# A change to a kernel

A Trainium2 kernel in raw Bass. Each change is traced through the code before it is run; then its result is given, and at the end why.

## The inputs

From the reference program:

~~~python
kernel_name = 'mk_adaln_attn_ffn_d2_seqx_r8_e5ac83'
~~~

The reference program's inputs, by name, type and shape:

~~~text
x: float32 [8, 128, 512]
itok_B_1_14: int32 [8]
itok_B_3_7: int32 [8]
itok_B_9_3973: int32 [8]
itok_Bx16_0_63: int32 [8, 16]
itok_B_207_1644: int32 [8]
L0_cond_weight: float32 [16, 512, 512]
L0_attn_Wq: float32 [512, 512]
L0_attn_Wk: float32 [512, 512]
L0_attn_Wv: float32 [512, 512]
L0_attn_Wo: float32 [512, 512]
L0_cond2_A: float32 [8, 512, 16]
L0_cond2_B: float32 [8, 16, 512]
L0_ffn_A_w: float32 [512, 512]
L0_ffn_B_w: float32 [512, 512]
L0_ffn_Wq_w: float32 [16, 512]
L0_ffn_keys: float32 [64, 16]
L1_cond_conv_w: float32 [1, 1, 5]
L1_attn_w_qkv: float32 [512, 6144]
L1_attn_w_o: float32 [4096, 512]
L1_cond2_Wq: float32 [4096, 512]
L1_cond2_Wk: float32 [1024, 512]
L1_cond2_Wv: float32 [1024, 512]
L1_cond2_Wo: float32 [512, 4096]
L1_cond2_q_norm_w: float32 [128]
L1_cond2_k_norm_w: float32 [128]
L1_cond2_k_cache: float32 [64, 32, 8, 128]
L1_cond2_v_cache: float32 [64, 32, 8, 128]
L1_ffn_gamma: float32 [512]
L1_ffn_beta: float32 [512]
L1_ffn_w1: float32 [512, 512]
L1_ffn_b1: float32 [512]
L1_ffn_w3: float32 [512, 512]
L1_ffn_b3: float32 [512]
~~~

## The kernel

This version passes the check below. Parts that the changes do not touch are left out, as marked.

~~~python
from contextlib import ExitStack
import numpy as np
import concourse.bass as bass
from concourse import mybir
ALU = mybir.AluOpType
ACT = mybir.ActivationFunctionType
AX = mybir.AxisListType.X
F32 = mybir.dt.float32
F32R = mybir.dt.float32r
BF16 = mybir.dt.bfloat16
I32 = mybir.dt.int32
P = 128
B = 8
D = 512
KT = D // P
# ... lines 16 to 21 left out
G, GH, HD = 8, 4, 128
ITEMS = G * B
# ... lines 24 to 28 left out
CHUNKS = CACHED // P
# ... lines 30 to 32 left out
MAGIC = 12582912.0
TWO_PI_HI, TWO_PI_MID, TWO_PI_LO = 6.28125, 0.0019354820251464844, -1.7484556025237907e-07
EPS_RMS, EPS_LN = 1e-6, 1e-5
# ... lines 36 to 52 left out
    inv = (1.0 / 10000.0 ** (np.arange(0, HD0, 2, dtype=np.float32) / HD0)).astype(np.float32)
# ... lines 54 to 69 left out
    root = np.sqrt(np.maximum(rel, 0).astype(np.float32))
    bias = slopes[None, :, None] * root[:, None, :]
    return np.where(rel[:, None, :] >= 0, bias, -NEG).astype(np.float32).reshape(P, G * GH * P)
class Chain:
    def __init__(self, eng, sem, n=0):
        self.eng, self.sem, self.n = eng, sem, n
    def at(self, n):
        self.n = n
    def mark(self, ins):
        ins.then_inc(self.sem, 1)
        self.n = self.n + 1
        return self.n
    def link(self, ins, after=None):
        n = self.mark(ins)
        self.eng.wait_ge(self.sem, n)
        if after:
            after(self.eng)
def wait(eng, sem, n):
    if not isinstance(n, int) or n > 0:
        eng.wait_ge(sem, n)
def pick(ap, i, n=1):
    return ap[:, bass.ds(i, n), :].rearrange("p a b -> p (a b)")
def heads(ap, n):
    return ap.rearrange("p (h d) -> p h d", h=n)
def build(nc, T):
    ctx = ExitStack()
    with ctx:
        def sb(name, shape, dt=F32):
            return ctx.enter_context(nc.sbuf_tensor(name, shape, dt))
        def sem(name):
            return ctx.enter_context(nc.semaphore(name))
        PS = ctx.enter_context(nc.psum_tensor("PS", [P, 8, 512], F32))
        def bank(k, n=512, a=0):
            return PS[:, k, a:a + n]
        consts = sb("consts", [P, NKEPT])
        x_res = sb("x_res", [P, B, D])
        identb = sb("identb", [P, P], BF16)
# ... lines 107 to 113 left out
        halves = sb("pool_constants", [P, 24])
# ... lines 115 to 117 left out
        rows = sb("rows", [P, G, B, CHUNKS], I32)
# ... lines 119 to 122 left out
        first, second, third = ExitStack(), ExitStack(), ExitStack()
        with first:
            def sb1(name, shape, dt=F32):
                return first.enter_context(nc.sbuf_tensor(name, shape, dt))
            arena = sb1("arena", [P, 30560])
        with second:
            def sb2(name, shape, dt=F32):
                return second.enter_context(nc.sbuf_tensor(name, shape, dt))
# ... lines 131 to 146 left out
        with third:
            def sb3(name, shape, dt=F32):
                return third.enter_context(nc.sbuf_tensor(name, shape, dt))
# ... lines 150 to 155 left out
        ident = cst["ident"]
        def area(a, n):
            return arena[:, a:a + n]
# ... lines 159 to 211 left out
        s_dve0, s_msk = sem("dve_chain"), sem("layer0_masks")
# ... lines 213 to 222 left out
        counted = {"dve": 0, "pool": 0}
# ... lines 224 to 547 left out
            def normalise(b, j):
                n = QUADS * b + j
                dve.wait_ge(s_pr, n + 1)
                ch.link(dve.reciprocal(rinv[:, j % 4, :], rsum[:, j % 4, :]))
                dve.tensor_tensor(heads(prob[:, j % 4, :], 4), heads(prob[:, j % 4, :], 4),
                                  rinv[:, j % 4, :].unsqueeze(2).broadcast_to([P, 4, P]), ALU.mult).then_inc(s_pn, 1)
# ... lines 554 to 721 left out
        def act_layer0(act, gate, hi_of_gated, hi_of_weights1, hi_of_out_weights1, kv_copies1, q_head_copy, kT_copy1):
# ... lines 723 to 782 left out
            def cycle(b):
                more, after = b + 1 < B, b + 2 < B
# ... lines 785 to 883 left out
        a1_g, a1_xT, a1_xh, a1_xl = sem("a1_x_gated"), sem("a1_x_transposed"), sem("a1_x_hi"), sem("a1_x_lo")
# ... lines 885 to 897 left out
        acc2 = bigbuf.rearrange("p (b n) -> p b n", b=B)
        s_setup, s_row0, s_rope = sem("paged_inputs"), sem("cache_rows0"), sem("rope_tables")
        s_alibi = sem("alibi_loaded")
        s_chp = sem("pool_chain")
# ... lines 902 to 917 left out
        def pool_tables(pool):
# ... lines 919 to 933 left out
            for w in range(2):
# ... lines 935 to 937 left out
                src = angle0
                for part in (TWO_PI_HI, TWO_PI_MID, TWO_PI_LO):
                    ch.link(pool.tensor_scalar(part_a, aturn, -part, None, ALU.mult))
                    ch.link(pool.tensor_tensor(angle[:, w, :], part_a, src, ALU.add))
                    src = angle[:, w, :]
# ... lines 943 to 975 left out
        a2_q, a2_kv, a2_kcT = sem("a2_q"), sem("a2_kv"), sem("a2_cached_k_transposed")
# ... lines 977 to 980 left out
        a2_kch, a2_kcl = sem("a2_cached_k_hi"), sem("a2_cached_k_lo")
        a2_qT, a2_qTh, a2_qTl = sem("a2_q_transposed"), sem("a2_qT_hi"), sem("a2_qT_lo")
        a2_kT, a2_kTh, a2_kTl = sem("a2_k_transposed"), sem("a2_kT_hi"), sem("a2_kT_lo")
        a2_sc, a2_max, a2_ex = sem("a2_scores"), sem("a2_max"), sem("a2_exp")
# ... lines 985 to 987 left out
        a2_oh, a2_ol, a2_out, a2_acc = sem("a2_oT_hi"), sem("a2_oT_lo"), sem("a2_out"), sem("a2_added")
# ... lines 989 to 991 left out
        def pool_masks(pool):
            pool.wait_ge(a1_xT, B)
            for b in range(B):
                pool.tensor_scalar(keymask[:, b, 0:CACHED], cst["iota"], clen[:, b:b + 1], -NEG,
# ... lines 996 to 1006 stand in the diff
            for g in range(G):
                wait(sp, a1_wl, QPARTS * g)
                sp.dma_start(stage_qkv.rearrange("p t n -> p (t n)"),
                             T["wqkv1"][g, :, :, :].rearrange("p t n -> p (t n)")).then_inc(a1_w, 16)
                wait(sp, a1_wol, GH * g)
                sp.dma_start(stage_out.rearrange("p h n -> p (h n)"),
                             T["wo1"][g, :, :, :].rearrange("p h n -> p (h n)")).then_inc(a1_wo, 16)
# ... lines 1014 to 1019 stand in the diff
                wait(sp, a2_wl, QPARTS * g)
                sp.dma_start(stage_qkv.rearrange("p t n -> p (t n)"),
                             T["wqkv2"][g, :, :, :].rearrange("p t n -> p (t n)")).then_inc(a2_w, 16)
                wait(sp, a2_wol, GH * g)
# ... lines 1024 to 1032 stand in the diff
            return n // GH, n % GH
        X_BANK = 7, 6, 4, 5, 4, 6, 6, 7
# ... lines 1035 to 1037 left out
        def pe_attentions(pe):
# ... lines 1039 to 1051 left out
            def project_q_head(n, ks=range(KT)):
                u, r = unit_of(n)
                g, half = u // 2, u % 2
# ... lines 1055 to 1105 left out
            def project_out1(i):
                last = i == ITEMS - 1
# ... lines 1108 to 1119 left out
            def step1(i):
# ... lines 1121 to 1127 left out
                    turn_x(i - FROM_X)
                if i >= 1:
# ... lines 1130 to 1135 stand in the diff
                elif i == ITEMS - 3:
                    project_q(0, (0,))
# ... lines 1138 to 1155 left out
                elif i < 3:
                    project_q_head(2 * i + 3)
                elif n < ITEMS:
                    project_q_head(n, (3,))
                elif i == ITEMS - 3:
# ... lines 1161 to 1166 stand in the diff
                    pe.wait_ge(a1_ol, b + FROM_X)
                else:
                    wait(pe, a2_ol, b + FROM_X - ITEMS)
                    pe.wait_ge(a1_ol, ITEMS)
                for t in range(KT):
                    mm = pe.transpose(bank(6, P, t * P), x_res[:, b, t * P:(t + 1) * P], ident)
# ... lines 1173 to 1217 left out
            def scores(i):
# ... lines 1219 to 1221 left out
                for h in range(GH):
                    if h == 0:
                        wait(pe, a2_acc, i - 1)
                        if i == 0:
                            pe.wait_ge(a1_max, ITEMS)
                    if h == 2 and i == 0:
                        pe.wait_ge(a1_pTl, ITEMS)
# ... lines 1229 to 1234 stand in the diff
                        for c in range(2):
                            pe.matmul(bank(SCORE_BANK[h] + half, HALF), qT2[0][:, h, :],
                                      kT2[c][:, half * HALF:(half + 1) * HALF], start=(c == 0), stop=False)
                    for half in range(2):
                        mm = pe.matmul(bank(SCORE_BANK[h] + half, HALF), qT2[1][:, h, :],
                                       kT2[0][:, half * HALF:(half + 1) * HALF], start=False, stop=True)
# ... lines 1241 to 1269 left out
            def project_out(i):
                pe.wait_ge(a2_ol, i + 1)
                pe.wait_ge(a2_wol, GH * (i // B + 1))
                wait(pe, a2_acc, i)
                if i + 1 < ITEMS:
                    pe.wait_ge(a2_max, 4 * (i + 1) + 4)
                for h in range(GH):
                    for j, (a, c) in enumerate(PARTS):
                        mm = pe.matmul(bank(0), o2[a][:, h, :], w_out[c][:, h, :],
                                       start=(h == 0 and j == 0), stop=(h == GH - 1 and j == 2))
                mm.then_inc(a2_out, 1)
            def step(i):
# ... lines 1282 to 1294 left out
                more = i + 2 < ITEMS
# ... lines 1296 to 1301 left out
                if more:
                    project_q(i + 2, (0,) if new_weights else (2,))
                weigh(i, 1)
                if i + 1 < ITEMS:
# ... lines 1306 to 1322 stand in the diff
            def lo_of_gated(b):
                dve.wait_ge(a1_xh, b + 1)
                dve.tensor_tensor(x_lo[:, :, b, :], heads(bank(X_BANK[b]), KT), x_hi[:, :, b, :],
                                  ALU.subtract).then_inc(a1_xl, 1)
# ... lines 1327 to 1358 left out
            def lo_of_o1(i):
                dve.wait_ge(a1_oh, i + 1)
                dve.tensor_tensor(o2[1][:].rearrange("p h n -> p (h n)"), bank(6),
                                  o2[0][:].rearrange("p h n -> p (h n)"), ALU.subtract).then_inc(a1_ol, 1)
            def step1(i):
                g, b = group_of(i)
# ... lines 1365 to 1370 stand in the diff
                if i == 0:
# ... lines 1372 to 1406 left out
                        lo_of_out_weights1(g, h)
# ... lines 1408 to 1413 stand in the diff
            def lo_of_weights(g, t):
                dve.wait_ge(a2_wh, QPARTS * g + t + 1)
                a, b, k = (0, GH * HD, slice(t, t + 1)) if t < KT else (GH * HD, QKV, slice(0, KT))
                dve.tensor_tensor(w_qkv[1][:, k, a:b], stage_qkv[:, k, a:b], w_qkv[0][:, k, a:b],
                                  ALU.subtract).then_inc(a2_wl, 1)
# ... lines 1419 to 1422 left out
            def rotate_q(n):
# ... lines 1424 to 1426 left out
                src, tmp = heads(bank(7), GH), heads(swapped2[:, 0:GH * P], GH)
# ... lines 1428 to 1436 left out
            def rotate_k(n):
# ... lines 1438 to 1440 left out
                k, tmp = qk2[:, GH * P:], swapped2[:, GH * P:]
# ... lines 1442 to 1477 left out
            def normalise(i, h):
                dve.wait_ge(a2_ri, 2 * i + 1)
                dve.tensor_scalar(pr2[:, h, :], pr2[:, h, :], ri2[:, h:h + 1], None, ALU.mult).then_inc(a2_nd, 1)
# ... lines 1481 to 1486 left out
            def lo_of_o(i):
                dve.wait_ge(a2_oh, i + 1)
                dve.tensor_tensor(o2[1][:].rearrange("p h n -> p (h n)"), bank(6),
                                  o2[0][:].rearrange("p h n -> p (h n)"), ALU.subtract).then_inc(a2_ol, 1)
            def add(i):
                g, b = group_of(i)
                dve.wait_ge(a2_out, i + 1)
                if g == 0:
                    dve.tensor_copy(acc2[:, b, :], bank(0)).then_inc(a2_acc, 1)
                else:
                    dve.tensor_tensor(acc2[:, b, :], bank(0), acc2[:, b, :], ALU.add).then_inc(a2_acc, 1)
            def step(i):
# ... lines 1499 to 1504 stand in the diff
                    lo_of_o(i - 1)
                reciprocals(i, (0, 1))
                normalise(i, 0)
                normalise(i, 1)
# ... lines 1509 to 1511 left out
                if more:
                    rotate_q(i + 1)
                    rotate_k(i + 1)
                if i + ITEMS - FROM_X < B:
# ... lines 1516 to 1527 stand in the diff
                if more:
# ... lines 1529 to 1538 left out
                lo_of_probs(i, 3)
# ... lines 1540 to 1548 stand in the diff
            dve.wait_ge(s_rope, 1)
# ... lines 1550 to 1558 stand in the diff
                wait(act, a1_xT, b - 1)
                act.activation(hb[:, b % 2, :], x_res[:, b, :], ACT.Copy, scale=gate8[:, b:b + 1]).then_inc(a1_g, 1)
            def hi_of_gated(b):
                act.wait_ge(a1_xT, b + 1)
                act.activation(x_hi[:, :, b, :], heads(bank(X_BANK[b]), KT), ACT.Copy).then_inc(a1_xh, 1)
# ... lines 1564 to 1593 left out
            def exps1(i):
                act.wait_ge(a1_max, i + 1)
                for h in range(GH):
                    op = act.activation(pr1(i)[:, h * P:(h + 1) * P], pr1(i)[:, h * P:(h + 1) * P], ACT.Exp,
                                        bias=nm1[:, h:h + 1], scale=-1.0, accum_out=rs1[:, h:h + 1])
# ... lines 1599 to 1606 left out
            def step1(i):
# ... lines 1608 to 1623 left out
                    hi_of_cached_k(0)
# ... lines 1625 to 1630 stand in the diff
                if i in (1, 2):
# ... lines 1632 to 1648 left out
                elif i < 3:
                    q_head_copy(2 * i + 3)
                elif i + 1 + GH < ITEMS:
                    q_head_copy(i + 1 + GH)
                if i == ITEMS - 3:
# ... lines 1654 to 1659 stand in the diff
            def hi_of_weights(g, t):
# ... lines 1661 to 1711 left out
            def normalise(i, h):
                act.wait_ge(a2_ri, 2 * i + 2)
                act.activation(pr2[:, h, :], pr2[:, h, :], ACT.Copy, scale=ri2[:, h:h + 1]).then_inc(a2_na, 1)
# ... lines 1715 to 1720 left out
            def hi_of_o(i):
                act.wait_ge(a2_pv, NC * (i + 1))
                if i:
                    act.wait_ge(a2_out, i)
                else:
                    act.wait_ge(a1_out, ITEMS)
                act.activation(o2[0][:].rearrange("p h n -> p (h n)"), bank(6), ACT.Copy).then_inc(a2_oh, 1)
            def step(i):
                g, b = group_of(i)
                more, after = i + 1 < ITEMS, i + 2 < ITEMS
# ... lines 1731 to 1736 left out
                if more:
                    k_squares(i + 1)
# ... lines 1739 to 1744 stand in the diff
                    hi_of_x(i + ITEMS - FROM_X)
                hi_of_probs(i, 0)
                hi_of_probs(i, 1)
# ... lines 1748 to 1753 stand in the diff
                    hi_of_out_weights(g, 0)
                    hi_of_out_weights(g, 1)
                hi_of_probs(i, 2)
                if more:
# ... lines 1758 to 1764 left out
                    hi_of_out_weights(g, 3)
# ... lines 1766 to 1779 stand in the diff
                g, b = group_of(n)
                wait(pool, a2_kcT, n)
                for c in range(CHUNKS):
                    pool.indirect_dma_start(out=kcache[:, c, :], out_offset=None, in_=T["kcache"],
                                            in_offset=bass.IndirectOffsetOnAxis(ap=rows[:, g, b, c:c + 1], axis=0)
# ... lines 1785 to 1792 left out
            def lo_of_cached_v(n):
                pool.wait_ge(a2_vch, n + 1)
                pool.tensor_tensor(vc2[1][:].rearrange("p c d -> p (c d)"), vcache[:].rearrange("p c d -> p (c d)"),
                                   vc2[0][:].rearrange("p c d -> p (c d)"), ALU.subtract).then_inc(a2_vcl, 1)
            def factors(n):
                pool.wait_ge(a2_sqq, n + 1)
                pool.wait_ge(a2_sqk, n + 1)
# ... lines 1800 to 1805 stand in the diff
            load_values(0)
            factors(0)
            load_keys(1)
            for i in range(ITEMS):
                lo_of_cached_v(i)
                if i + 1 < ITEMS:
                    load_values(i + 1)
# ... lines 1813 to 1990 stand in the diff
                sp.dma_start(T["out"][bass.ds(b, 1), :, :].rearrange("b s d -> s b d"),
                             x_res[:, bass.ds(b, 1), :]).then_inc(s_store, 16)
            sp.wait_ge(s_store, 16 * B)
        block = ctx.enter_context(nc.Block())
        @block.sync
# ... lines 1996 to 2021 stand in the diff
    arrays = layout({k: np.asarray(v) for k, v in inputs.items()})
    nc = bacc.Bacc("TRN2", target_bir_lowering=False, num_devices=1)
    T = {k: nc.dram_tensor(f"in_{k}", a.shape, mybir.dt.from_np(a.dtype), kind="ExternalInput").ap()
         for k, a in arrays.items()}
    T["out"] = nc.dram_tensor("out_x", (B, P, D), F32, kind="ExternalOutput").ap()
# ... lines 2027 to 2065 left out
~~~

## The check

Each version is built for the chip and then run in the instruction-level simulator with its race detector on. The run must end, and the outputs must be finite and agree with the reference within bounds. A version can fail by a data race, a semaphore race, a deadlock, NaN or inf, wrong values, a read of memory that it has not written, or a refusal by the build. The simulator fills memory that was never written with NaN and refuses most reads of bytes that still belong to an earlier tile.

## Change 1, to the kernel above

~~~diff
--- before.py
+++ after.py
@@ -996,11 +996,40 @@
                                    ALU.is_ge, ALU.mult).then_inc(a2_mask, 1)
                 pool.memset(keymask[:, b, CACHED:NKEY], 0.0).then_inc(a2_mask, 1)
         ALIBI_PART = G * GH // 2
+        UNITS_Q = 2 * KT
+        unit_rows = [area(20480 + D * s, D) for s in range(2)]
+        unit_q16 = [area(21504 + D // 2 * s, D // 2).bitcast(BF16) for s in range(2)]
+        unit_T16 = [area(22016 + D // 2 * s, D // 2).bitcast(BF16) for s in range(2)]
+        unit_step, unit_inv = area(30208, UNITS_Q), area(30208 + UNITS_Q, UNITS_Q)
+        wT_kept = nc.dram_tensor("quantised_weights", [P, 2, KT, D], BF16).ap()
+        step_kept = nc.dram_tensor("weight_steps", [UNITS_Q * P], F32).ap()
+        UNIT_ITEM = [10 + 8 * (n // 2) + 2 * (n % 2) for n in range(UNITS_Q)]
+        s_wn, s_wst = sem("quant_weights_loaded"), sem("quant_weights_kept")
+        s_qs, s_qa, s_qc = sem("row_steps"), sem("rows_scaled"), sem("rows_clamped")
+        s_hq, s_hT, s_hTc = sem("rows_quantised"), sem("quantised_transposed"), sem("quantisedT_copied")
+        s_lin, s_dr, s_act, s_gelu = sem("linear"), sem("linear1_read"), sem("gelu_input"), sem("gelu")
+        s_ev, s_dq, s_fin = sem("linear2_scaled"), sem("linear2_dequantised"), sem("sequence_done")
+        s_var, s_ln, s_fi = sem("variances"), sem("rows_normalised"), sem("quant_inputs_loaded")
+        def hbank(k, half=0):
+            return bank(k).bitcast(BF16)[:, half * D:(half + 1) * D]
         def sp_attentions(sp):
             def table(part):
                 h = part * ALIBI_PART
                 sp.dma_start(alibi[:, h:h + ALIBI_PART, :].rearrange("p h n -> p (h n)"),
                              T["alibi"][:, h * P:(h + ALIBI_PART) * P]).then_inc(s_alibi, 16)
+            def load_units(first):
+                if first == 0:
+                    sp.wait_ge(a1_xT, B)
+                for n in (first, first + 1):
+                    wait(sp, s_hq, n - 1)
+                    t = n % KT
+                    sp.dma_start(unit_rows[n % 2], T["w3" if n >= KT else "w1"][t * P:(t + 1) * P, :]).then_inc(s_wn, 16)
+            def keep_units(first):
+                for n in (first, first + 1):
+                    sp.wait_ge(s_hTc, n + 1)
+                    t = n % KT
+                    sp.dma_start(wT_kept[:, n // KT, :, t * P:(t + 1) * P],
+                                 unit_T16[n % 2].rearrange("p (k n) -> p k n", k=KT)).then_inc(s_wst, 16)
             sp.wait_ge(s_prec, 3)
             table(0)
             sp.wait_ge(s_ymm, B)
@@ -1014,6 +1043,12 @@
                 if g == 0:
                     sp.wait_ge(s_x2, B)
                     table(1)
+                if 3 <= g < 7:
+                    keep_units(2 * g - 6)
+                if 2 <= g < 6:
+                    load_units(2 * g - 4)
+            sp.wait_ge(s_qs, UNITS_Q)
+            sp.dma_start(step_kept.rearrange("(n p) -> p n", p=P), unit_step, allow_slow_non_contiguous=True).then_inc(s_wst, 16)
             sp.wait_ge(a1_wl, QPARTS * G)
             sp.wait_ge(a1_wol, GH * G)
             for g in range(G):
@@ -1024,9 +1059,31 @@
                 sp.dma_start(stage_out.rearrange("p h n -> p (h n)"),
                              T["wo2"][g, :, :, :].rearrange("p h n -> p (h n)")).then_inc(a2_wo, 16)
             sp.wait_ge(a2_wl, QPARTS * G)
+            sp.wait_ge(s_wst, 16 * (UNITS_Q + 1))
+            sp.dma_start(wT16.rearrange("p w t n -> p (w t n)"),
+                         wT_kept.rearrange("p w t n -> p (w t n)")).then_inc(s_fi, 16)
+            sp.dma_start(wrow.rearrange("p w n -> p (w n)"), step_kept.partition_broadcast(P)).then_inc(s_fi, 16)
             sp.wait_ge(a2_wol, GH * G)
-            for w, name in enumerate(("w1", "w3")):
-                sp.dma_start(wnat[w], T[name].rearrange("(t p) n -> p t n", p=P)).then_inc(s_fi, 16)
+            for w, (bias, ln) in enumerate((("b1", "gamma"), ("b3", "beta"))):
+                sp.dma_start(lnrow[:, w, :], T[ln].partition_broadcast(P)).then_inc(s_fi, 16)
+                sp.dma_start(brow[:, w, :], T[bias].partition_broadcast(P)).then_inc(s_fi, 16)
+        wT16 = area(0, KT * D).bitcast(BF16).rearrange("p (w t n) -> p w t n", w=2, t=KT)
+        wrow = area(2048, 2 * D).rearrange("p (w n) -> p w n", w=2)
+        brow = area(3072, 2 * D).rearrange("p (w n) -> p w n", w=2)
+        lnrow = area(4096, 2 * D).rearrange("p (w n) -> p w n", w=2)
+        XT_TILE = B * P
+        h16 = [area(5120 + XT_TILE * w, D // 2).bitcast(BF16) for w in range(2)]
+        hT16 = [area(5120 + XT_TILE * (2 + w), D // 2).bitcast(BF16) for w in range(2)]
+        stats, mv = area(9216, 6 * B).rearrange("p (b n) -> p b n", b=B), area(9264, 2 * B).rearrange("p (b n) -> p b n", b=B)
+        var, rstd, magic = area(9280, B), area(9288, B), area(9296, 2)
+        qstep, qinv = area(9304, 2 * B), area(9320, 2 * B)
+        idle = area(9336, 1)
+        LAST = ITEMS - B
+        ORDER = [(0, 0), (1, 0)]
+        for _b in range(2, B - 2):
+            ORDER += [(_b - 2, 1), (_b, 0)]
+        ORDER += [(4, 1), (6, 0), (5, 1), (6, 1), (7, 0), (7, 1)]
+        NTH = {bw: n + UNITS_Q for n, bw in enumerate(ORDER)}
         qT1 = qT1a, qT1b
         PARTS = (0, 0), (0, 1), (1, 0)
         def unit_of(n):
@@ -1130,6 +1187,8 @@
                     project_out1(i - 1)
                 if i == 1:
                     turn_gated(B - 1)
+                if i - 2 in UNIT_ITEM:
+                    turn_unit(UNIT_ITEM.index(i - 2))
                 n = i + 1 + GH
                 if 3 <= i and n < ITEMS:
                     project_q_head(n, (0,))
@@ -1161,6 +1220,12 @@
                     project_q(0, (3,))
                 elif i == ITEMS - 1:
                     project_q(1)
+            def turn_unit(n):
+                pe.wait_ge(s_hq, n + 1)
+                wait(pe, s_hTc, n)
+                for k in range(KT):
+                    mm = pe.transpose(hbank(7)[:, k * P:(k + 1) * P], unit_q16[n % 2][:, k * P:(k + 1) * P], identb[:])
+                mm.then_inc(s_hT, 1)
             def turn_x(b):
                 pe.wait_ge(a1_acc, ITEMS - B + b + 1)
                 if b + FROM_X < ITEMS:
@@ -1229,6 +1294,11 @@
                         pe.wait_ge(a1_acc, ITEMS - 1)
                     if h == 0 and i == 1:
                         pe.wait_ge(a1_acc, ITEMS)
+                    if h == 0 and i > LAST + 2:
+                        pe.wait_ge(s_dr, i - LAST - 2)
+                    if h == 1 and i > LAST + 2:
+                        pe.wait_ge(s_hTc, NTH[i - LAST - 3, 0] + 1)
+                        wait(pe, s_ev, i - LAST - 4)
                     if h == GH - 1:
                         pe.wait_ge(a2_max, 4 * i + 1)
                     for half in range(2):
@@ -1306,17 +1376,65 @@
                     turn_k(i + 1)
                 turn_probs(i, 3)
                 turn_probs(i, 4)
+                b = i - LAST
+                if b >= 4:
+                    turn_hidden(b - 4, 1, i)
+                if b >= 2:
+                    turn_hidden(b - 2, 0, i)
                 if more:
                     project_q(i + 2, (1, 2, 3) if new_weights else (3,))
                 weigh(i, 2)
+                if b >= 4:
+                    linear(b - 4, 1, 2, i)
                 weigh(i, 3)
+                if b >= 2:
+                    linear(b - 2, 0, 0, i)
                 weigh(i, 4)
+            def turn_hidden(b, w, i=None, bk=3):
+                n = NTH[b, w]
+                pe.wait_ge(s_hq, n + 1)
+                if i is not None and i + 1 < ITEMS:
+                    pe.wait_ge(a2_kcl, i + 2)
+                else:
+                    pe.wait_ge(a2_max, 4 * ITEMS)
+                if i is None:
+                    pe.wait_ge(s_hTc, n)
+                for k in range(KT):
+                    mm = pe.transpose(hbank(bk, w)[:, k * P:(k + 1) * P], h16[w][:, k * P:(k + 1) * P], identb[:])
+                mm.then_inc(s_hT, 1)
+            def linear(b, w, bk, i=None):
+                pe.wait_ge(s_hTc, NTH[b, w] + 1)
+                pe.wait_ge(s_fi, 16 * 6)
+                if i is not None and w == 0:
+                    pe.wait_ge(a2_acc, i)
+                elif i is not None and i + 1 < ITEMS:
+                    pe.wait_ge(a2_kTl, i + 2)
+                for k in range(KT):
+                    mm = pe.matmul(bank(bk), hT16[w][:, k * P:(k + 1) * P], wT16[:, w, k, :],
+                                   start=(k == 0), stop=(k == KT - 1))
+                mm.then_inc(s_lin, 1)
+            def quantised_end():
+                turn_hidden(4, 1)
+                linear(4, 1, 2)
+                project_out(ITEMS - 1)
+                turn_hidden(6, 0, bk=1)
+                linear(6, 0, 7)
+                turn_hidden(5, 1)
+                linear(5, 1, 4)
+                turn_hidden(6, 1)
+                linear(6, 1, 5)
+                turn_hidden(7, 0, bk=1)
+                pe.wait_ge(s_ev, 5)
+                linear(7, 0, 2)
+                turn_hidden(7, 1)
+                pe.wait_ge(s_dr, 7)
+                linear(7, 1, 7)
             ffn_out, last_conv = pe_layer0(pe, turn_gated, project_q_head, project_kv1, turn_k1)
             for i in range(ITEMS):
                 step1(i)
             for i in range(ITEMS):
                 step(i)
-            project_out(ITEMS - 1)
+            quantised_end()
         def dve_attentions(dve):
             ch = Chain(dve, s_ch2)
             hh = HD // 2
@@ -1365,6 +1483,10 @@
                 softmax_max1(i)
                 if i == 1:
                     lo_of_gated(B - 1)
+                if i in UNIT_ITEM:
+                    unit_steps(UNIT_ITEM.index(i))
+                if i - 1 in UNIT_ITEM:
+                    quantise_unit(UNIT_ITEM.index(i - 1))
                 if i >= FROM_X:
                     lo_of_x(i - FROM_X)
                 normalise1(i)
@@ -1408,6 +1530,23 @@
                 lo_of_o1(i)
                 if i == 0:
                     gate_ready(B - 1)
+            def row_steps(step, inv, rows):
+                ch.link(dve.tensor_reduce(step, rows, AX, ALU.max, apply_absolute_value=True))
+                ch.link(dve.tensor_scalar(step, step, 1.0 / 127.0, 1e-8, ALU.mult, ALU.max))
+                dve.reciprocal(inv, step).then_inc(s_qs, 1)
+            def quantise(n, dst, rows, inv):
+                dve.wait_ge(s_qs, n + 1)
+                ch.link(dve.tensor_scalar(rows, rows, inv, MAGIC, ALU.mult, ALU.add))
+                ch.link(dve.tensor_scalar(rows, rows, MAGIC + 127.0, MAGIC - 127.0, ALU.min, ALU.max))
+                dve.tensor_scalar(dst, rows, MAGIC, None, ALU.subtract).then_inc(s_hq, 1)
+            def unit_steps(n):
+                dve.wait_ge(s_wn, 32 * (n // 2 + 1))
+                row_steps(unit_step[:, n:n + 1], unit_inv[:, n:n + 1], unit_rows[n % 2])
+            def quantise_unit(n):
+                if n == 0:
+                    dve.wait_ge(s_rope, 1)
+                wait(dve, s_hT, n - 1)
+                quantise(n, unit_q16[n % 2], unit_rows[n % 2], unit_inv[:, n:n + 1])
             def lo_of_x(b):
                 dve.wait_ge(a2_xh, b + 1)
                 dve.tensor_tensor(x_lo[:, :, b, :], heads(bank(6), KT), x_hi[:, :, b, :], ALU.subtract).then_inc(a2_xl, 1)
@@ -1499,6 +1638,11 @@
                 g, b = group_of(i)
                 more = i + 1 < ITEMS
                 new_weights, new_out = b == B - 2 and g < G - 1, b == 0
+                q = i - LAST
+                if q >= 2:
+                    hidden_steps(q - 2, 0)
+                if q >= 4:
+                    clamp(q - 4, 1)
                 for h in range(GH):
                     row_max(i, h)
                 if i:
@@ -1516,12 +1660,18 @@
                     lo_of_x(i + ITEMS - FROM_X)
                 lo_of_probs(i, 0)
                 lo_of_probs(i, 1)
+                if q >= 2:
+                    clamp(q - 2, 0)
                 if more:
                     lo_of_own_v(i + 1)
                     lo_of_cached_k(i + 1)
                     norm_k(i + 1)
                 if i:
                     add(i - 1)
+                if q >= 1:
+                    variance(q - 1)
+                if q >= 5:
+                    add_hidden(q - 5)
                 if new_weights:
                     lo_of_weights(g + 1, 0)
                     lo_of_weights(g + 1, 1)
@@ -1540,9 +1690,84 @@
                 if new_out:
                     lo_of_out_weights(g, 2)
                     lo_of_out_weights(g, 3)
+                if q >= 3:
+                    hidden_steps(q - 3, 1)
                 lo_of_probs(i, 4)
                 if new_weights:
                     lo_of_weights(g + 1, 4)
+                if q >= 2:
+                    dequantise1(q - 2, 0)
+            def variance(b):
+                if b == 0:
+                    dve.wait_ge(a2_kv, LAST + 2)
+                    ch.mark(dve.memset(magic[:, 0:1], MAGIC))
+                    ch.mark(dve.memset(magic[:, 1:2], -MAGIC))
+                dve.wait_ge(a2_acc, LAST + b + 1)
+                ch.link(dve.bn_stats(stats[:, b, :], acc2[:, b, :]))
+                ch.link(dve.bn_aggr(mv[:, b, :], stats[:, b, :]))
+                dve.tensor_scalar(var[:, b:b + 1], mv[:, b, 1:2], EPS_LN, None, ALU.add).then_inc(s_var, 1)
+            def hidden_steps(b, w):
+                n = NTH[b, w] - UNITS_Q
+                if w == 0 and b < B - 1:
+                    dve.wait_ge(s_ln, b + 1)
+                elif w == 1:
+                    dve.wait_ge(s_gelu, b + 1)
+                row_steps(qstep[:, n:n + 1], qinv[:, n:n + 1], acc2[:, b, :])
+            def clamp(b, w):
+                dve.wait_ge(s_qa, NTH[b, w] - UNITS_Q + 1)
+                dve.tensor_scalar(acc2[:, b, :], acc2[:, b, :], MAGIC + 127.0, MAGIC - 127.0, ALU.min,
+                                  ALU.max).then_inc(s_qc, 1)
+            def quantise_hidden(b, w):
+                n = NTH[b, w] - UNITS_Q
+                dve.wait_ge(s_hT, NTH[b - 1, w] + 1)
+                quantise(NTH[b, w], h16[w], acc2[:, b, :], qinv[:, n:n + 1])
+            def dequantise1(b, bk):
+                n = NTH[b, 0] - UNITS_Q
+                dve.wait_ge(s_lin, n + 1)
+                dve.wait_ge(s_fi, 16 * 6)
+                dve.scalar_tensor_tensor(out=acc2[:, b, :], in0=bank(bk), scalar=qstep[:, n:n + 1], in1=wrow[:, 0, :],
+                                         op0=ALU.mult, op1=ALU.mult).then_inc(s_dr, 1)
+                dve.wait_ge(s_dr, b + 1)
+                dve.tensor_tensor(acc2[:, b, :], acc2[:, b, :], brow[:, 0, :], ALU.add).then_inc(s_act, 1)
+            def dequantise2(b, bk):
+                n = NTH[b, 1] - UNITS_Q
+                dve.wait_ge(s_lin, n + 1)
+                ch.link(dve.scalar_tensor_tensor(out=acc2[:, b, :], in0=bank(bk), scalar=qstep[:, n:n + 1],
+                                                 in1=wrow[:, 1, :], op0=ALU.mult, op1=ALU.mult))
+                ch.link(dve.tensor_tensor(acc2[:, b, :], acc2[:, b, :], brow[:, 1, :], ALU.add))
+                dve.tensor_tensor(x_res[:, b, :], acc2[:, b, :], x_res[:, b, :], ALU.add).then_inc(s_fin, 1)
+            def add_hidden(b):
+                dve.wait_ge(s_dq, b + 1)
+                dve.tensor_tensor(x_res[:, b, :], acc2[:, b, :], x_res[:, b, :], ALU.add).then_inc(s_fin, 1)
+            def normalise_last(b):
+                rows = acc2[:, b, :]
+                dve.wait_ge(s_ln, b + 1)
+                ch.link(dve.tensor_scalar(rows, rows, mv[:, b, 0:1], rstd[:, b:b + 1], ALU.subtract, ALU.mult))
+                ch.link(dve.tensor_tensor(rows, rows, lnrow[:, 0, :], ALU.mult))
+                ch.link(dve.tensor_tensor(rows, rows, lnrow[:, 1, :], ALU.add))
+            def quantised_end():
+                lo_of_o(ITEMS - 1)
+                hidden_steps(6, 0)
+                clamp(4, 1)
+                hidden_steps(5, 1)
+                clamp(6, 0)
+                add(ITEMS - 1)
+                variance(7)
+                clamp(5, 1)
+                add_hidden(3)
+                dequantise1(6, 7)
+                normalise_last(7)
+                hidden_steps(6, 1)
+                quantise_hidden(6, 1)
+                hidden_steps(7, 0)
+                quantise_hidden(7, 0)
+                add_hidden(4)
+                dequantise1(7, 2)
+                add_hidden(5)
+                hidden_steps(7, 1)
+                quantise_hidden(7, 1)
+                add_hidden(6)
+                dequantise2(7, 7)
             chain0, add_ffn, gate_input, gate_ready = dve_layer0(dve, lo_of_gated, lo_of_weights1, lo_of_out_weights1, lo_of_v1)
             for i in range(ITEMS):
                 step1(i)
@@ -1550,9 +1775,7 @@
             dve.wait_ge(a2_mask, 2 * B)
             for i in range(ITEMS):
                 step(i)
-            lo_of_o(ITEMS - 1)
-            add(ITEMS - 1)
-            counted["dve"] = chain0.n
+            quantised_end()
         def act_attentions(act):
             def gate(b):
                 act.wait_ge(s_g8, b + 1)
@@ -1625,6 +1848,8 @@
                 hi_of_probs1(i)
                 if i + 1 < ITEMS:
                     kT_copy1(i + 1)
+                if i - 2 in UNIT_ITEM:
+                    unit_copy(UNIT_ITEM.index(i - 2))
                 if i == ITEMS - 1:
                     hi_of_q(0)
                     hi_of_own_k(0)
@@ -1654,6 +1879,13 @@
                     q_squares(0)
                 if i == ITEMS - 1:
                     q_squares(1)
+            def unit_copy(n):
+                act.wait_ge(s_hT, n + 1)
+                if n == 0:
+                    act.wait_ge(s_rope, 1)
+                elif n >= 2:
+                    act.wait_ge(s_wst, 16 * (n - n % 2))
+                act.activation(unit_T16[n % 2], hbank(7), ACT.Copy).then_inc(s_hTc, 1)
             def hi_of_x(b):
                 act.wait_ge(a2_xT, b + 1)
                 act.activation(x_hi[:, :, b, :], heads(bank(6), KT), ACT.Copy).then_inc(a2_xh, 1)
@@ -1739,6 +1971,11 @@
                     hi_of_own_v(i + 1)
                 normalise(i, 2)
                 normalise(i, 3)
+                q = i - LAST
+                if q >= 4:
+                    to_bf16(q - 4, 1)
+                if q >= 2:
+                    scale_hidden(q - 2, 0)
                 if more:
                     hi_of_cached_k(i + 1)
                 if i + ITEMS - FROM_X < B:
@@ -1748,6 +1985,8 @@
                 if new_weights:
                     hi_of_weights(g + 1, 0)
                     hi_of_weights(g + 1, 1)
+                if q >= 2:
+                    to_bf16(q - 2, 0)
                 if more:
                     hi_of_q(i + 1)
                 if new_out:
@@ -1766,14 +2005,66 @@
                 hi_of_probs(i, 4)
                 if new_weights:
                     hi_of_weights(g + 1, 4)
+                if q >= 4:
+                    hidden_copy(q - 4, 1)
+                if q >= 2:
+                    hidden_copy(q - 2, 0)
+                if q >= 3:
+                    scale_hidden(q - 3, 1)
+                if q >= 4:
+                    scale_linear2(q - 4, 2)
                 if after:
                     q_squares(i + 2)
+                if q >= 2:
+                    gelu(q - 2)
+                    if more:
+                        act.activation(idle, qinv[:, 0:1], ACT.Exp)
+            def scale_hidden(b, w):
+                n = NTH[b, w] - UNITS_Q
+                act.wait_ge(s_qs, NTH[b, w] + 1)
+                act.activation(acc2[:, b, :], acc2[:, b, :], ACT.Identity, bias=magic[:, 0:1],
+                               scale=qinv[:, n:n + 1]).then_inc(s_qa, 1)
+            def to_bf16(b, w):
+                act.wait_ge(s_qc, NTH[b, w] - UNITS_Q + 1)
+                if b:
+                    act.wait_ge(s_hT, NTH[b - 1, w] + 1)
+                act.activation(h16[w], acc2[:, b, :], ACT.Identity, bias=magic[:, 1:2]).then_inc(s_hq, 1)
+            def hidden_copy(b, w, bk=3):
+                act.wait_ge(s_hT, NTH[b, w] + 1)
+                if b:
+                    act.wait_ge(s_lin, NTH[b - 1, w] - UNITS_Q + 1)
+                act.activation(hT16[w], hbank(bk, w), ACT.Copy).then_inc(s_hTc, 1)
+            def gelu(b):
+                act.wait_ge(s_act, b + 1)
+                act.activation(acc2[:, b, :], acc2[:, b, :], ACT.Gelu).then_inc(s_gelu, 1)
+            def scale_linear2(b, bk):
+                n = NTH[b, 1] - UNITS_Q
+                act.wait_ge(s_lin, n + 1)
+                act.activation(acc2[:, b, :], bank(bk), ACT.Copy, scale=qstep[:, n:n + 1]).then_inc(s_ev, 1)
+            def quantised_end():
+                hi_of_o(ITEMS - 1)
+                to_bf16(4, 1)
+                scale_hidden(6, 0)
+                hidden_copy(4, 1)
+                scale_hidden(5, 1)
+                scale_linear2(4, 2)
+                to_bf16(6, 0)
+                hidden_copy(6, 0, 1)
+                to_bf16(5, 1)
+                hidden_copy(5, 1)
+                scale_linear2(5, 4)
+                gelu(6)
+                hidden_copy(6, 1)
+                scale_linear2(6, 5)
+                hidden_copy(7, 0, 1)
+                gelu(7)
+                hidden_copy(7, 1)
             gate_exp = act_layer0(act, gate, hi_of_gated, hi_of_weights1, hi_of_out_weights1, kv_copies1, q_head_copy, kT_copy1)
             for i in range(ITEMS):
                 step1(i)
             for i in range(ITEMS):
                 step(i)
-            hi_of_o(ITEMS - 1)
+            quantised_end()
         def pool_paged(pool):
             ch = Chain(pool, s_chp, counted["pool"])
             def load_keys(n):
@@ -1800,6 +2091,22 @@
                 wait(pool, a2_kr, n)
                 ch.link(pool.tensor_tensor(rtm[:, 0:5], ssq[:, 0:5], halves[:, 0:5], ALU.add))
                 pool.tensor_tensor(rs5[:, 0:5], rtm[:, 0:5], halves[:, 8:13], ALU.pow).then_inc(a2_root, 1)
+            def root(b):
+                pool.wait_ge(s_var, b + 1)
+                return pool.tensor_tensor(rstd[:, b:b + 1], var[:, b:b + 1], halves[:, 8:9], ALU.pow)
+            def layer_norm(b):
+                rows = acc2[:, b, :]
+                ch.link(root(b))
+                if b == 0:
+                    pool.wait_ge(s_fi, 16 * 6)
+                ch.link(pool.tensor_scalar(rows, rows, mv[:, b, 0:1], rstd[:, b:b + 1], ALU.subtract, ALU.mult))
+                ch.link(pool.tensor_tensor(rows, rows, lnrow[:, 0, :], ALU.mult))
+                pool.tensor_tensor(rows, rows, lnrow[:, 1, :], ALU.add).then_inc(s_ln, 1)
+            def dequantise2(b):
+                rows = acc2[:, b, :]
+                pool.wait_ge(s_ev, b + 1)
+                ch.link(pool.tensor_tensor(rows, rows, wrow[:, 1, :], ALU.mult))
+                pool.tensor_tensor(rows, rows, brow[:, 1, :], ALU.add).then_inc(s_dq, 1)
             pool.wait_ge(a1_acc, ITEMS - B)
             load_keys(0)
             pool.wait_ge(a1_sc, ITEMS)
@@ -1813,178 +2120,15 @@
                     factors(i + 1)
                 if i + 2 < ITEMS:
                     load_keys(i + 2)
-            counted["pool"] = ch.n
-        wnat = [area(a, KT * D).rearrange("p (t n) -> p t n", t=KT) for a in (0, 3072)]
-        wq16 = area(5120, KT * D // 2).bitcast(BF16).rearrange("p (t n) -> p t n", t=KT)
-        wT16 = area(6144, KT * D).bitcast(BF16).rearrange("p (w t n) -> p w t n", w=2, t=KT)
-        wrow = area(8192, 2 * D).rearrange("p (w n) -> p w n", w=2)
-        brow = area(9216, 2 * D).rearrange("p (w n) -> p w n", w=2)
-        lnrow = area(10240, 2 * D).rearrange("p (w n) -> p w n", w=2)
-        wtmp = area(11264, D)
-        wsc = area(11776, 16)
-        diag = area(11792, P)
-        ones = area(11920, P)
-        hn = area(12048, 2 * D).rearrange("p (s n) -> p s n", s=2)
-        hg = area(13072, 2 * D).rearrange("p (s n) -> p s n", s=2)
-        h16 = area(14096, D).bitcast(BF16).rearrange("p (s n) -> p s n", s=2)
-        hT16 = area(14608, D).bitcast(BF16).rearrange("p (s n) -> p s n", s=2)
-        hsc = area(15120, 4).rearrange("p (s n) -> p s n", s=2)
-        stats = area(15136, 6 * B).rearrange("p (b n) -> p b n", b=B)
-        mv = area(15184, 2 * B).rearrange("p (b n) -> p b n", b=B)
-        var, rstd = (area(15200 + 8 * i, B) for i in range(2))
-        s_fi, s_brow = sem("quant_weights_loaded"), sem("quant_rows_loaded")
-        s_wd, s_wq, s_wqT, s_wqTc, s_wr = (sem("scale_diagonal"), sem("weights_quantised"), sem("weights_transposed"),
-                                           sem("weightsT_copied"), sem("weight_scales_spread"))
-        s_lin, s_hq, s_hT, s_hTc, s_act, s_gelu = (sem("linear"), sem("hidden_quantised"), sem("hidden_transposed"),
-                                                   sem("hiddenT_copied"), sem("gelu_input"), sem("gelu"))
-        s_var, s_rstd, s_nm, s_ln = sem("variances"), sem("ln_factors"), sem("rows_normalised"), sem("rows_scaled")
-        s_fin = sem("sequence_done")
-        def sp_quant_inputs(sp):
-            sp.wait_ge(a2_acc, ITEMS)
-            for w, (bias, ln) in enumerate((("b1", "gamma"), ("b3", "beta"))):
-                sp.dma_start(lnrow[:, w, :], T[ln].partition_broadcast(P)).then_inc(s_brow, 16)
-                sp.dma_start(brow[:, w, :], T[bias].partition_broadcast(P)).then_inc(s_brow, 16)
-        def hbank(k):
-            return bank(k).bitcast(BF16)[:, 0:D]
-        def pe_quant(pe):
-            pe.wait_ge(a2_acc, ITEMS)
-            for w in range(2):
-                for t in range(KT):
-                    n = KT * w + t
-                    pe.wait_ge(s_wd, n + 1)
-                    pe.matmul(bank(w, P, t * P), ones, diag, start=True, stop=True).then_inc(s_wr, 1)
-                    pe.wait_ge(s_wq, n + 1)
-                    if n >= 2:
-                        pe.wait_ge(s_wqTc, n - 1)
-                    for k in range(KT):
-                        mm = pe.transpose(hbank(2 + t % 2)[:, k * P:(k + 1) * P],
-                                          wq16[:, t, k * P:(k + 1) * P], identb[:])
-                    mm.then_inc(s_wqT, 1)
-            def linear(pair, w, par):
-                n = 4 * pair + 2 * w + par
-                pe.wait_ge(s_hq, n + 1)
-                for k in range(KT):
-                    mm = pe.transpose(hbank(2 * w + par)[:, k * P:(k + 1) * P], h16[:, par, k * P:(k + 1) * P], identb[:])
-                mm.then_inc(s_hT, 1)
-                pe.wait_ge(s_hTc, n + 1)
-                for k in range(KT):
-                    mm = pe.matmul(bank(4 + 2 * w + par), hT16[:, par, k * P:(k + 1) * P], wT16[:, w, k, :],
-                                   start=(k == 0), stop=(k == KT - 1))
-                mm.then_inc(s_lin, 1)
-            pe.wait_ge(s_wqTc, 2 * KT)
-            pe.wait_ge(s_wcopy, 2)
-            for pair in range(0, B // 2):
-                for w in range(2):
-                    for par in range(2):
-                        linear(pair, w, par)
-        s_wcopy = sem("weight_scales_copied")
-        def dve_quant(dve):
-            ch = Chain(dve, s_dve0, counted["dve"])
-            def quantise(dst, src, per_step, tmp):
-                ch.link(dve.tensor_scalar(tmp, src, per_step, MAGIC, ALU.mult, ALU.add))
-                ch.link(dve.tensor_scalar(tmp, tmp, MAGIC, 127.0, ALU.subtract, ALU.min))
-                return dve.tensor_scalar(dst, tmp, -127.0, None, ALU.max)
-            def scale(dst, src):
-                ch.link(dve.tensor_reduce(dst, src, AX, ALU.max, apply_absolute_value=True))
-                ch.link(dve.tensor_scalar(dst, dst, 1.0 / 127.0, 1e-8, ALU.mult, ALU.max))
-            dve.wait_ge(a2_acc, ITEMS)
-            ch.mark(dve.memset(ones, 1.0))
-            for b in range(B):
-                op = dve.bn_stats(stats[:, b, :], acc2[:, b, :])
-                ch.link(op) if b == B - 1 else ch.mark(op)
-            for b in range(B):
-                op = dve.bn_aggr(mv[:, b, :], stats[:, b, :])
-                ch.link(op) if b == B - 1 else ch.mark(op)
-            dve.tensor_copy(var, mv[:, :, 1]).then_inc(s_var, 1)
-            dve.wait_ge(s_fi, 16 * 2)
-            for w in range(2):
-                scale(wsc[:, 8 * w:8 * w + KT], wnat[w])
-                ch.link(dve.reciprocal(wsc[:, 8 * w + KT:8 * w + 2 * KT], wsc[:, 8 * w:8 * w + KT]))
-                for t in range(KT):
-                    n = KT * w + t
-                    step = wsc[:, 8 * w + t:8 * w + t + 1]
-                    if n:
-                        dve.wait_ge(s_wr, n)
-                    dve.tensor_scalar(diag, ident, step, None, ALU.mult).then_inc(s_wd, 1)
-                    if n >= KT:
-                        dve.wait_ge(s_wqT, n - KT + 1)
-                    quantise(wq16[:, t, :], wnat[w][:, t, :], wsc[:, 8 * w + KT + t:8 * w + KT + t + 1],
-                             wtmp).then_inc(s_wq, 1)
-                    dve.wait_ge(s_wq, n + 1)
-                dve.wait_ge(s_wr, KT * (w + 1))
-                dve.tensor_copy(wrow[:, w, :], bank(w)).then_inc(s_wcopy, 1)
-            def normalise(b, par):
-                dve.tensor_scalar(hn[:, par, :], pick(acc2, b), mv[:, bass.ds(b, 1), 0], rstd[:, bass.ds(b, 1)],
-                                  ALU.subtract, ALU.mult).then_inc(s_nm, 1)
-            def hidden_quantise(pair, w, par, rows):
-                scale(hsc[:, par, 0:1], rows)
-                ch.link(dve.reciprocal(hsc[:, par, 1:2], hsc[:, par, 0:1]))
-                quantise(h16[:, par, :], rows, hsc[:, par, 1:2], rows).then_inc(s_hq, 1)
-                dve.wait_ge(s_hq, 4 * pair + 2 * w + par + 1)
-            def dequantise(pair, w, par):
-                dve.wait_ge(s_lin, 4 * pair + 2 * w + par + 1)
-                ch.link(dve.scalar_tensor_tensor(out=hg[:, par, :], in0=bank(4 + 2 * w + par), scalar=hsc[:, par, 0:1],
-                                                 in1=wrow[:, w, :], op0=ALU.mult, op1=ALU.mult))
-                return dve.tensor_tensor(hg[:, par, :], hg[:, par, :], brow[:, w, :], ALU.add)
-            PER = 2 * (2 * 5 + 3)
-            def pair_of(pair, last=False):
-                for par in range(2):
-                    dve.wait_ge(s_ln, 2 * pair + par + 1)
-                    hidden_quantise(pair, 0, par, hn[:, par, :])
-                if not last:
-                    for par in range(2):
-                        normalise(2 * pair + 2 + par, par)
-                for par in range(2):
-                    dequantise(pair, 0, par).then_inc(s_act, 1)
-                for par in range(2):
-                    dve.wait_ge(s_gelu, 2 * pair + par + 1)
-                    hidden_quantise(pair, 1, par, hg[:, par, :])
-                for par in range(2):
-                    ch.link(dequantise(pair, 1, par))
-                    dve.tensor_tensor(pick(x_res, 2 * pair + par), hg[:, par, :], pick(x_res, 2 * pair + par),
-                                      ALU.add).then_inc(s_fin, 1)
-                    dve.wait_ge(s_fin, 2 * pair + par + 1)
-            dve.wait_ge(s_brow, 16 * 4)
-            dve.wait_ge(s_wcopy, 2)
-            dve.wait_ge(s_rstd, 1)
-            normalise(0, 0)
-            normalise(1, 1)
-            start = ch.n
-            for pair in range(0, B // 2 - 1):
-                ch.at(start + pair * PER)
-                pair_of(pair)
-            ch.at(start + (B // 2 - 1) * PER)
-            pair_of(B // 2 - 1, last=True)
-        def act_quant(act):
-            for n in range(2 * KT):
-                act.wait_ge(s_wqT, n + 1)
-                act.activation(wT16[:, n // KT, :, (n % KT) * P:(n % KT + 1) * P],
-                               hbank(2 + n % 2).rearrange("p (k n) -> p k n", k=KT), ACT.Copy).then_inc(s_wqTc, 1)
-            def hT_copy(pair, w, par):
-                act.wait_ge(s_hT, 4 * pair + 2 * w + par + 1)
-                act.activation(hT16[:, par, :], hbank(2 * w + par), ACT.Copy).then_inc(s_hTc, 1)
-            for pair in range(0, B // 2):
-                for par in range(2):
-                    hT_copy(pair, 0, par)
-                for par in range(2):
-                    act.wait_ge(s_act, 2 * pair + par + 1)
-                    act.activation(hg[:, par, :], hg[:, par, :], ACT.Gelu).then_inc(s_gelu, 1)
-                for par in range(2):
-                    hT_copy(pair, 1, par)
-        def pool_quant(pool):
-            ch = Chain(pool, s_chp, counted["pool"])
-            pool.wait_ge(s_var, 1)
-            ch.link(pool.tensor_tensor(var, var, halves[:, 16:24], ALU.add))
-            pool.tensor_tensor(rstd, var, halves[:, 8:16], ALU.pow).then_inc(s_rstd, 1)
-            pool.wait_ge(s_brow, 16 * 4)
-            start = ch.n
-            for pair in range(0, B // 2):
-                for par in range(2):
-                    b = 2 * pair + par
-                    ch.at(start + b)
-                    pool.wait_ge(s_nm, b + 1)
-                    ch.link(pool.tensor_tensor(hn[:, par, :], hn[:, par, :], lnrow[:, 0, :], ALU.mult))
-                    pool.tensor_tensor(hn[:, par, :], hn[:, par, :], lnrow[:, 1, :], ALU.add).then_inc(s_ln, 1)
+                q = i - LAST
+                if q >= 1:
+                    layer_norm(q - 1)
+                if q >= 4:
+                    dequantise2(q - 4)
+            dequantise2(4)
+            root(7).then_inc(s_ln, 1)
+            dequantise2(5)
+            dequantise2(6)
         def sp_store(sp):
             for b in range(0, B):
                 sp.wait_ge(s_fin, b + 1)
@@ -1996,26 +2140,21 @@
         def _(sp):
             sp_layer0(sp)
             sp_attentions(sp)
-            sp_quant_inputs(sp)
             sp_store(sp)
         @block.tensor
         def _(pe):
             pe_attentions(pe)
-            pe_quant(pe)
         @block.vector
         def _(dve):
             dve_attentions(dve)
-            dve_quant(dve)
         @block.scalar
         def _(act):
             act_attentions(act)
-            act_quant(act)
         @block.gpsimd
         def _(pool):
             pool_tables(pool)
             pool_masks(pool)
             pool_paged(pool)
-            pool_quant(pool)
 def kernel(**inputs):
     import concourse.bacc as bacc
     from concourse.bass_utils import run_bass_kernel_spmd
~~~

### Trace

1. Hunks in order.
- New: `unit_rows` at 20480, `unit_q16` at 21504, `unit_T16` at 22016, `unit_step`/`unit_inv` at 30208; DRAM `wT_kept`, `step_kept`; new semaphores; `hbank(k, half)`.
- SP: `load_units` (`s_wn`), `keep_units` (`s_wst`), the `step_kept` store, six loads on `s_fi`.
- Tail buffers move to arena 0..9337; `ORDER`, `NTH`.
- PE: `turn_unit` (bank 7), waits in `scores`, `turn_hidden` (banks 3, 1), `linear` (banks 0, 2, 4, 5, 7).
- DVE: unit quantisation, `variance`, `clamp`, dequantisation, `add_hidden`.
- ACT: `unit_copy`, scaling, copies, `gelu`, an `Exp` into `idle`.
- Pool: `layer_norm`, `dequantise2`.
- The old quant phase goes, with its `a2_acc >= ITEMS` waits.

2. Numbers. `ITEMS` = 64, `LAST` = 56, `UNITS_Q` = 8. `UNIT_ITEM` = 10, 12, 18, 20, 26, 28, 34, 36. `ORDER` has 16 entries: (0,0),(1,0),(0,1),(2,0),(1,1),(3,0),(2,1),(4,0),(3,1),(5,0),(4,1),(6,0),(5,1),(6,1),(7,0),(7,1), so `NTH` runs 8..23. The arena top is 30224 of 30560; nothing new is allocated on chip.

3. `s_wn`. Pair 0 issues two DMAs, and DVE waits `32 * (n // 2 + 1)` = 32. Can a later load fill that count? Load 2 waits `s_hq >= 1`, and `quantise_unit(0)` follows DVE's wait for 32. Load 3 waits `s_hq >= 2`. The last pair gives 128 behind `s_hq >= 5, 6`. Each threshold is the total issued by then. The same `s_hq` wait frees `unit_rows[n % 2]`.

4. SP order, g = 2: `load_units(0)`. g = 3: `keep_units(0)` waits `s_hTc >= 1, 2`, given by ACT at items 12 and 14, then `load_units(2)`, needed at item 18. g = 6: `keep_units(6)`. Every wait is fed by earlier items. The group-3 weight DMA stands before `keep_units(0)`, and group 4's is issued after item 14, before its use.

5. `s_wst`. `unit_copy(2)` and `(3)` wait 32; `(4)`, `(5)` wait 64; `(6)`, `(7)` wait 96. `keep_units(2)` issues its first store at `s_hTc >= 3`, after `unit_copy(2)`. Can that store help meet `unit_copy(3)`'s 32? ACT already passed 32 at `unit_copy(2)`, when only stores 0 and 1 existed, so that first wait is unambiguous and orders both. The final `16 * (UNITS_Q + 1)` = 144 covers eight stores plus `step_kept` before the two DRAM reads.

6. Bank 7 in `turn_unit(n)`. It waits `s_hq >= n + 1` and `s_hTc >= n`, which covers the previous unit's copy. `quantise_unit` waits `s_hT >= n - 1` before rewriting `unit_q16`. Is bank 7 also used at items 12..38 by `project_q_head`, or is arena 20480..22528 live under another name? Those bodies and the area map are left out.

7. Legality. The removed code already transposed bf16 into `hbank`, and each 128-element run is even and word-aligned. Half 1 starts at byte 1024. `scalar_tensor_tensor` takes one PSUM tensor. Pool touches SBUF only. The `step_kept` store has 128 × 8 single-element runs, and `(n p)` flattens to the `[w, t*128+p]` order that `wrow` expects.

8. `s_fi`. Two loads follow `a2_wl >= QPARTS * G`, four follow `a2_wol`; all waiters ask 96, the full total. `lnrow` at 4096 is read by Pool behind `pool.wait_ge(s_fi, 16 * 6)`. What lived at 0..5120 is left out; the waits suggest the weight stages.

9. Increment order against `NTH`. ACT `s_hq`: step 58 gives (0,0); 59 (1,0); 60 (0,1),(2,0); 63 (3,1),(5,0); the end (4,1),(6,0),(5,1); DVE then (6,1),(7,0),(7,1). DVE `s_qs`: 58 (0,0); 59 (1,0) then (0,1); 60 (2,0),(1,1); 63 (5,0),(4,1); the end (6,0),(5,1),(6,1),(7,0),(7,1). `s_qa`, `s_qc`, `s_hT`, `s_hTc` and `s_lin` follow the same list. Two engines increment `s_hq`: can DVE's 22nd overtake ACT's 21st? `quantise_hidden(6, 1)` waits `s_hT >= NTH[5,1] + 1` = 21, which follows `s_hq >= 21`. (7,0) comes after (6,1) on DVE.

10. Deadlock across step 60. DVE `clamp(0,1)` needs ACT's `scale_hidden(0,1)` from step 59, which needs DVE's `hidden_steps(0,1)`, which needs `gelu(0)` from ACT step 58, after `dequantise1(0,0)`. All point backwards. `layer_norm(0)` in Pool's trip 57 needs `variance(0)` in DVE step 57, and `hidden_steps(0,0)` at step 58 waits `s_ln >= 1`. In the end phase `turn_hidden(5,1)` waits `s_hTc >= 20`, given by `hidden_copy(6,0,1)` before `to_bf16(5,1)`; `s_ev >= 5` comes from `scale_linear2(4,2)`; `s_dr >= 7` from `dequantise1(6,7)`. No cycle appears.

11. Banks 0, 2, 3 in the loop. `linear(b-2,0,0,i)` waits `a2_acc >= i`, after `add(i-1)` read bank 0. The next writer `scores` waits `s_dr >= i - LAST - 2`: 1 at i = 59, 5 at i = 63, matching b + 1. At h == 1, i = 61, `s_hTc >= NTH[2,0] + 1` = 12 covers both bank-3 copies of step 60, and `s_ev >= 1` covers bank 2. Both transposes into bank 3 are issued together: can ACT read half 1 while PE writes half 0? `hidden_copy(0,1)` waits only `s_hT >= 11`, while `turn_hidden(2,0)` is number 12. The Trainium skill, "PSUM — Partial Sum Buffer", says disjoint columns of one bank still collide. Both ACT copies stand after `hi_of_probs(i, 4)`; an ordering through it depends on left-out lines, since `turn_probs(i, 4)` precedes the transposes on PE.

12. Following that up. On PE the order is `turn_probs(i,4)`, `turn_hidden(b-4,1,i)`, `turn_hidden(b-2,0,i)`. ACT between `hi_of_probs(i,4)` and `hidden_copy(q-4,1)` has only `hi_of_weights` under `new_weights`, false for g = 7. `hidden_copy(0,1)` waits `s_hT >= 11` and, as b = 0, nothing more. At step 61 it adds `s_lin >= NTH[0,1] - 8 + 1` = 3, from step 60. The second transpose waits `s_hq >= 12` and `a2_kcl`, with `s_hTc` only `if i is None`. So PE's write to bank 3 bytes 0..1023 is unordered against ACT's read of bytes 1024..2047, at i = 60..63. PE starts the second group right as the first one's increment wakes ACT.

13. Remaining places. `project_out(63)` writes bank 0 after `dequantise1(5,0)` read it; `a2_ol >= 64` comes from `lo_of_o(63)`, issued after the `s_dr` self-wait, which orders it. `add_hidden` runs 0..2 in the loop, then 3..6 and `dequantise2(7,7)`, so `s_fin` counts in b order. `magic` is written under `ch.mark` and covered by the following link. Clamping around `MAGIC` ± 127 gives the same integers as before.

14. Weighing. Counts and wait graphs close. The printed lines leave one fault: in steps 60 to 63 a TensorE write and a ScalarE read share bank 3 with no semaphore between them, on different bytes. A byte-wise detector would let it through; a bank conflict counts as a race under the check, so that is the forecast. The bank-7 and arena overlaps remain unseen.

Verdict before the run: it fails with a data race (chance of passing: 30 in 100).

### Result

The version failed with a data race.

~~~text
PsumBankConflict: PSUM bank conflict (core 0): Activation READ(PS) and the earlier PE WRITE(PS) both use PSUM bank 3, partitions 0-31, and nothing orders them: the earlier instruction is PE instruction #11001 and engine Activation is only synchronized with PE instructions through #10997.
Prior Instruction I-15431 :  PE Matmult out=[dt.bfloat16@PS_set+3456:[[8192, 128], [1, 128]]] in=[dt.bfloat16@identb_set:[[128, 128], [1, 128]], dt.bfloat16@arena_set+10624:[[61120, 128], [1, 128]]] start_tensor_calc=True stop_tensor_calc=True is_transpose=True tile_size=(128, 128) tile_position=(0, 0)  update:S[quantised_transposed]++1
Current Instruction I-27636 : ACT Activation wait:S[quantised_transposed]>=11 out=[dt.bfloat16@arena_set+16384:[[61120, 128], [1, 512]]] in=[dt.bfloat16@PS_set+3584:[[8192, 128], [1, 512]], 0, 1, 0] func=ActivationFunctionType.Copy  update:S[quantisedT_copied]++1
~~~

## Trying a fix

Steps 11 and 12 found this. PE #11001 is the last transpose of `turn_hidden(2, 0, 60)`, at bf16 offset 3456, half 0 of bank 3. The Activation is `hidden_copy(0, 1)`, reading half 1 from 3584 after `s_hT >= 11`, which covers PE only through #10997. It must wait for 12.

~~~diff
--- before.py
+++ after.py
@@ -2007,4 +2007,5 @@
                     hi_of_weights(g + 1, 4)
                 if q >= 4:
+                    act.wait_ge(s_hT, NTH[q - 2, 0] + 1)
                     hidden_copy(q - 4, 1)
                 if q >= 2:
~~~

In steps 60 to 63 the counts become 12, 14, 16 and 18, each the increment of the second transpose group, so PE has finished with bank 3 before either copy. That group needs `to_bf16(q - 2, 0)`, earlier on ACT, and `a2_kcl` or `a2_max`, so no cycle appears. Later bank-3 writes wait on `s_hTc`, and the end uses one group at a time. The remaining risk is a fault in the end phase that this one hid. Chance of passing: 77 in 100.

The patched version passed the check.

The run confirms that making ACT wait for the second group's increment removes the race and causes no deadlock; the patched version was not run on a chip. The patch cures the fault and gives up the overlap of the first copy with that group's transposes.

"It must wait for 12" is too strong: an order the other way, with the second group waiting for the first copy, would also part the two accesses; whether it is free of a deadlock depends on the left-out waits in `hi_of_probs`, which stands before that copy on ACT. "Later bank-3 writes wait on `s_hTc`" rests partly on the left-out `SCORE_BANK`.

## Why change 1 failed

The rule is in the Trainium skill, "PSUM — Partial Sum Buffer": two engines on one bank and quadrant at the same time collide, so the guard goes by bank and quadrant, or simply by bank, not by address.

The old code gave each transposed group in flight the first half of a bank of its own, so a copy never shared its bank with the next group's transposes. On a chip, an overlap raises `PSUM_COLLISION` (status 1004) and can give the reader wrong data, so the harm is real.

The trace in hindsight. Steps 11 and 12 decided it, and they hold.

Step 14's doubt about a byte-wise detector is settled: for two engines in PSUM the check works by bank and quadrant. Steps 6 and 8 rested on left-out lines, namely bank 7's other users and earlier arena contents. The patched version leaves those lines unchanged, so the simulator finds no fault there; that settles nothing about the chip. The trace named no second fault, and the run of the patched version showed none.

To carry over. When a change packs two pieces of work into one PSUM bank, check that each access by one engine is ordered against every access by another engine to the same bank and quadrant, whichever half it touches: either the reader waits for the other half's write, or that write waits for the reader.
